# A change to a kernel

A Trainium2 kernel in raw Bass for eight cores. Each change is traced through the code before it is run; then its result is given, and at the end why.

## The inputs

From the reference program:

~~~python
kernel_name = 'mk_rec_standalone_d1_rec_r8_6b3016'
~~~

The reference program's inputs, by name, type and shape, before any split over the cores:

~~~text
r_x: float32 [512, 40, 64]
L0_rec_Wq0: float32 [128, 64]
L0_rec_Wk0: float32 [128, 64]
L0_rec_Wv0: float32 [128, 64]
L0_rec_Wr0: float32 [128, 64]
L0_rec_lnw0: float32 [128]
L0_rec_lnb0: float32 [128]
L0_rec_Wq1: float32 [128, 128]
L0_rec_Wk1: float32 [128, 128]
L0_rec_Wv1: float32 [128, 128]
L0_rec_Wr1: float32 [128, 128]
L0_rec_lnw1: float32 [128]
L0_rec_lnb1: float32 [128]
L0_rec_Wq2: float32 [128, 128]
L0_rec_Wk2: float32 [128, 128]
L0_rec_Wv2: float32 [128, 128]
L0_rec_Wr2: float32 [128, 128]
L0_rec_lnw2: float32 [128]
L0_rec_lnb2: float32 [128]
L0_rec_Wf: float32 [1, 5120]
L0_rec_bf: float32 [1]
~~~

## The kernel

This version passes the check below. Parts that the changes do not touch are left out, as marked.

~~~python
import concourse.bass as bass
from concourse import mybir
from contextlib import ExitStack
CORES = 8
B, F, E0, D, H, HD, LAYERS = 512, 40, 64, 128, 2, 64, 3
SAMPLES = B // CORES
Q, K, V, R = range(4)
SPT = 3
P = SPT * F
ROWS = -(-SAMPLES // SPT)
TILES = 4
STREAM_TILES = [3, 4, 4, 4, 4, 3]
STREAMS = len(STREAM_TILES)
STREAM_START = [sum(STREAM_TILES[:s]) for s in range(STREAMS)]
assert sum(STREAM_TILES) == ROWS and max(STREAM_TILES) == TILES
SPG = SPT * TILES
TOK = TILES * P
TH = TILES * H
UNITS = STREAMS * LAYERS
LAYER_WEIGHTS = {0: 1, 2: 2}
SCORES_WEIGHTS = {1: 1, 3: 2}
READ_OUT_SLOT = 3
WIDE = 128
PAD = P - F
X_BUFS, PAD_BUFS, NORM_BUFS = 4, 2, 4
EPS = 1e-5
W_SCALE = 64.0
P_SCALE = 64.0
S_SCALE = 1.0 / HD ** 0.5 / W_SCALE
def build(nc, x, w0_qk, w0_vr, w12, ln, read_out, out):
    f32 = mybir.dt.float32
    f16 = mybir.dt.float16
    ALU = mybir.AluOpType
    ACT = mybir.ActivationFunctionType
    AX = mybir.AxisListType
    ctx = ExitStack()
    with ctx:
        def sb(name, shape, dt=f32):
            return ctx.enter_context(nc.sbuf_tensor(name, shape, dt))
        def pb(name, banks=1):
            return ctx.enter_context(nc.psum_tensor(name, [128, banks * 512], f32))
        def sem(name):
            return ctx.enter_context(nc.semaphore(name))
        ident = sb("ident", [128, 128])
        centred = sb("centred", [128, 128])
        minus_ident = sb("minus_ident", [128, 128], f16)
        in_sample = sb("in_sample", [P, SPT])
        minus_half = sb("minus_half", [P, TILES])
        warm = sb("warm", [128, 1])
        zeros = sb("zeros", [128, 512], f16)
        w0_qk_in = sb("w0_qk_in", [D, 2, 2 * E0])
        w0_vr_in = sb("w0_vr_in", [2 * E0, 2 * D])
        w12_in = sb("w12_in", [D, LAYERS - 1, 4, D])
        ln_in = sb("ln_in", [D, 2, LAYERS - 1])
        affine = sb("affine", [D, LAYERS - 1, D])
        w_qk = sb("w_qk", [D, 2, D])
# ... lines 57 to 62 left out
        wf_sum = sb("wf_sum", [P, 1])
# ... lines 64 to 66 left out
        neg_bf = sb("neg_bf", [P, 1])
        x_t = sb("x_t", [2 * E0, ROWS * P])
        x0 = sb("x0", [2 * E0, STREAMS, TOK + WIDE - P], f16)
        x_hi = sb("x_hi", [D, X_BUFS, TOK + WIDE - P], f16)
        x_lo = sb("x_lo", [D, X_BUFS, TOK + WIDE - P], f16)
        q_hi = sb("q_hi", [D, PAD_BUFS, PAD + SPG * P], f16)
        q_lo = sb("q_lo", [D, PAD_BUFS, PAD + SPG * P], f16)
        y_hi = sb("y_hi", [D, H, TOK], f16)
        y_lo = sb("y_lo", [D, H, TOK], f16)
        v_hi = sb("v_hi", [P, 2, TILES, D], f16)
        v_lo = sb("v_lo", [P, 2, TILES, D], f16)
        smax = sb("smax", [P, TH])
        shifted = sb("shifted", [P, TH, F])
        expd = sb("expd", [P, 2, TH, F])
        ssum = sb("ssum", [P, TH])
        rsum = sb("rsum", [P, TH])
        rsum_own = sb("rsum_own", [P, 2, TH, SPT])
        probs = sb("probs", [P, TH, SPT, F])
        pt_hi = sb("pt_hi", [P, 2, TH, WIDE], f16)
        pt_lo = sb("pt_lo", [P, 2, TH, WIDE], f16)
        o_sb = sb("o_sb", [P, 2, TILES, D])
        stats = sb("stats", [P, 2, TILES, 6])
        mean_var = sb("mean_var", [P, NORM_BUFS, TILES, 2])
        var_eps = sb("var_eps", [P, 2, TILES])
        neg_mean = sb("neg_mean", [P, 2, TILES])
        rstd = sb("rstd", [P, NORM_BUFS, TILES])
        normed = sb("normed", [P, STREAMS, TILES, D])
        weighed = sb("weighed", [P, 2, TILES, D])
        dot_terms = sb("dot_terms", [P, 2, TILES, D])
        dots = sb("dots", [P, ROWS])
        centred_dots = sb("centred_dots", [P, ROWS])
        neg_z = sb("neg_z", [P, ROWS])
        e_y = sb("e_y", [ROWS, SPT])
        d_y = sb("d_y", [ROWS, SPT])
        y_out = sb("y_out", [ROWS, SPT])
        y_ps = pb("y_ps", H)
        vr_ps = pb("vr_ps", 2)
        pt_ps = pb("pt_ps", 2)
        s_ps, xt_ps = pb("s_ps"), pb("xt_ps")
        w_ps = xt_ps
        def a_view(l):
            if l == 0:
                return vr_ps[:].rearrange("p (h c) -> p h c", h=H)[:, :, 0:D]
            return w_ps[:, 0:H * D].rearrange("p (h d) -> p h d", h=H)
# ... lines 111 to 118 left out
        masks_built = sem("masks_built")
# ... lines 120 to 135 left out
        wf_ready = sem("wf_ready")
# ... lines 137 to 149 left out
        rsum_done = sem("rsum_done")
        rsum_own_done = sem("rsum_own_done")
        probs_done = [sem("probs_a_done"), sem("probs_b_done")]
        pt_ready = [sem("pta_ready"), sem("ptb_ready")]
        pt_hi_copied = [sem("pta_hi_copied"), sem("ptb_hi_copied")]
        pt_lo_copied = sem("pt_lo_copied")
        vr_ready = sem("vr_ready")
        v_hi_copied = sem("v_hi_copied")
        v_lo_copied = sem("v_lo_copied")
        o_ready = sem("o_ready")
        relu_done = sem("relu_done")
        stats_done = sem("stats_done")
        mean_var_done = sem("mean_var_done")
        var_eps_done = sem("var_eps_done")
        neg_mean_done = sem("neg_mean_done")
        rstd_done = sem("rstd_done")
        normed_done = sem("normed_done")
        weighed_done = sem("weighed_done")
        dots_done = sem("dots_done")
        dve_dots_done = sem("dve_dots_done")
        centred_done = sem("centred_done")
        z_done = sem("z_done")
        logits_ready = sem("logits_ready")
# ... lines 173 to 177 left out
        def layer(k):
            return k // STREAMS
        def stream(k):
            return k % STREAMS
        def exists(k):
            return 0 <= k < UNITS
        def last_layer(k):
            return layer(k) == LAYERS - 1
        def tiles(k):
            return STREAM_TILES[stream(k)]
        def over_slots(slot):
            for k in range(-1, UNITS + 2):
                slot(k)
        def pe_subtracts(k):
            return 1 < k < STREAMS
        def loaded_once(k):
            return k < 3
        def at_once(k):
            return layer(k) > 0 and k < UNITS - 1
        def first_inputs(k):
            return [n for n in (2 * k + 2, 2 * k + 3) if 0 <= n < STREAMS]
        def to_normalise(k):
            return [n for n in (k - 3, k - 2) if exists(n) and (n < UNITS - 2) == (n == k - 3)]
        def dve_dots(k):
            return tiles(k) if k == UNITS - 1 else 2
        def to_sum(k):
            return [n for n in (k - 4,) if k < UNITS and exists(n) and last_layer(n)]
        def to_centre(k):
            return [n for n in (k - 4,) if k < UNITS and exists(n) and last_layer(n)]
        def x_lo_wait(engine, k):
            if layer(k) == 0:
                engine.wait_ge(x0_lo_copied, k + 1)
            else:
                engine.wait_ge(x_lo_copied, k - STREAMS + 1)
        def x_of(buf, k):
            return buf[:, k % (STREAMS if layer(k) == 0 else X_BUFS), :]
        def x_columns(buf, k):
            return x_of(buf, k)[:, 0:tiles(k) * P]
        def x_tile(buf, k, t):
            return x_of(buf, k)[:, t * P:t * P + WIDE]
        def q_columns(buf, k):
            n = tiles(k) * SPT
            return buf[:, k % PAD_BUFS, PAD:PAD + n * P].rearrange("p (n w) -> p n w", w=P)[:, :, 0:F]
        def q_window(buf, k, n):
            at = PAD + n * P - n % SPT * F
            return buf[:, k % PAD_BUFS, at:at + WIDE]
        def by_sample(ap, n):
            return ap.rearrange("p (n f) -> p n f", n=n)
        def pt_view(k):
            nt = tiles(k)
            return pt_ps[0:P, :].rearrange("p (h c) -> p h c", h=2)[:, :, 0:nt * P].rearrange("p h (a f) -> p h a f", f=P)
        def vr_banks(k):
            return y_ps if k == UNITS - 1 else vr_ps
        def vr_view(n, k):
            nt = tiles(k)
            return vr_banks(k)[0:P, :].rearrange("p (t n d) -> p t n d", n=2, d=D)[:, 0:nt, n, :]
        x_loads = ((0, 1), (1, 2), (2, 3), (3, 4), (4, STREAMS))
        def x_part(k):
            return slice(0, E0) if loaded_once(k) else slice(0, 2 * E0)
        @block.sync
        def _(sp):
            def load_x(i):
                first, end = x_loads[i]
                stop = STREAM_START[end] if end < STREAMS else ROWS
                cols = slice(STREAM_START[first] * P, stop * P)
                sp.dma_start(x_t[x_part(first), cols], x[x_part(first), cols]).then_inc(x_loaded[i], 16)
            def load_w12(l):
                sp.dma_start(w12_in[:, l - 1, :, :].rearrange("p n d -> p (n d)"),
                             w12[:, (l - 1) * 4 * D:l * 4 * D]).then_inc(w12_loaded[l - 1], 16)
# ... lines 247 to 260 left out
        def _(pool):
            pool.memset(ident[:], 0.0).then_inc(masks_set, 1)
            pool.memset(in_sample[:], P_SCALE).then_inc(masks_set, 1)
            pool.memset(minus_half[:], -0.5).then_inc(masks_built, 1)
            pool.wait_ge(masks_set, 2)
            pool.affine_select(out=ident[:], in_=ident[:], compare_op=ALU.not_equal, fill=1.0, base=0,
                               pattern=[[-1, 128]], channel_multiplier=1).then_inc(masks_built, 1)
            pool.affine_select(out=in_sample[:], in_=in_sample[:], compare_op=ALU.is_ge, fill=0.0, base=0,
                               pattern=[[-F, SPT]], channel_multiplier=1).then_inc(masks_set, 1)
            pool.wait_ge(masks_set, 3)
            pool.affine_select(out=in_sample[:], in_=in_sample[:], compare_op=ALU.is_ge, fill=0.0, base=F - 1,
                               pattern=[[F, SPT]], channel_multiplier=-1).then_inc(masks_built, 1)
            pool.wait_ge(masks_built, 3)
            pool.affine_select(out=centred[:], in_=ident[:], compare_op=ALU.is_ge, fill=-1.0, base=D - 2,
                               pattern=[[0, 128]], channel_multiplier=-1).then_inc(masks_built, 1)
            pool.tensor_scalar(minus_ident[:], ident[:], -1.0, None, ALU.mult).then_inc(masks_built, 1)
            pool.memset(x_hi[:], 1.0).then_inc(x_hi_padded, 1)
            def copy_x0_lo(k):
                if k == 3:
                    pool.wait_ge(affine_built, 2 * (LAYERS - 1))
                if k == 4:
                    pool.wait_ge(probs_done[1], 1)
                pool.wait_ge(x0_lo_copied, k)
                pool.wait_ge(x_hi_copied, k + 1)
                at = STREAM_START[k] * P
                own = x_columns(x0, k)[E0:]
                pool.tensor_tensor(own, x_t[E0:, at:at + tiles(k) * P], own, ALU.subtract).then_inc(x0_lo_copied, 1)
                pool.wait_ge(x0_lo_copied, k + 1)
            def affine_matrices():
                pool.wait_ge(ln_loaded, 16)
                pool.wait_ge(masks_built, 4)
                for l in range(LAYERS - 1):
                    pool.tensor_scalar(affine[:, l, 0:D - 1], centred[:, 0:D - 1], ln_in[:, 0, l:l + 1], None, ALU.mult)\
                        .then_inc(affine_built, 1)
                    pool.tensor_copy(affine[:, l, D - 1:D], ln_in[:, 1, l:l + 1]).then_inc(affine_built, 1)
            def read_out_weights():
                pool.wait_ge(read_out_loaded, 16)
                wf, lnw, lnb = (read_out_in[:, n * D:(n + 1) * D] for n in range(3))
                pool.tensor_tensor(wf_scaled[:], wf, lnw, ALU.mult).then_inc(wf_step, 1)
                pool.tensor_tensor(wf_bias[:], wf, lnb, ALU.mult).then_inc(wf_step, 1)
                pool.wait_ge(wf_step, 2)
                pool.tensor_scalar(neg_wf_bias[:], wf_bias[:], -1.0, None, ALU.mult).then_inc(wf_step, 1)
                pool.tensor_scalar(neg_bf[:], read_out_in[:, 3 * D:], -1.0, None, ALU.mult).then_inc(wf_step, 1)
            def own_inverses(k):
                th = tiles(k) * H
                pool.wait_ge(rsum_done, k + 1)
                pool.tensor_tensor(rsum_own[:, k % 2, 0:th, :],
                                   rsum[:, 0:th].rearrange("p (a b) -> p a b", b=1).to_broadcast([P, th, SPT]),
                                   in_sample[:].rearrange("p (a b) -> p a b", a=1).to_broadcast([P, th, SPT]),
                                   ALU.mult).then_inc(rsum_own_done, 1)
            def normalise(k):
                nt = tiles(k)
# ... lines 313 to 341 left out
            def slot(k):
                one = k - 1
                if k == -1:
                    affine_matrices()
                if k < 1:
                    for n in first_inputs(k):
                        if not loaded_once(n):
                            copy_x0_lo(n)
                if exists(one):
                    own_inverses(one)
                    pool.wait_ge(rsum_own_done, one + 1)
                    normalise(one)
                if k == 1:
                    for n in first_inputs(k):
                        copy_x0_lo(n)
                if k == READ_OUT_SLOT:
                    read_out_weights()
                for n in to_normalise(k):
                    if last_layer(n) and dve_dots(n) < tiles(n):
                        weigh(n)
                    inverse_deviation(n)
                    if not last_layer(n):
                        apply_norm(n)
            over_slots(slot)
        @block.scalar
        def _(act):
# ... lines 368 to 371 left out
            def copy_x_hi(k):
                cols = tiles(k) * P
                if layer(k) == 0:
                    act.wait_ge(x_loaded[[i for i, (a, b) in enumerate(x_loads) if a <= k < b][0]], 16)
                    at = STREAM_START[k] * P
                    parts = x_part(k)
                    act.activation(x_columns(x0, k)[parts], x_t[parts, at:at + cols], ACT.Copy).then_inc(x_hi_copied, 1)
                else:
                    act.wait_ge(x_hi_padded, 1)
                    act.wait_ge(x_lo_padded, 1)
                    act.wait_ge(xt_ready, k - STREAMS + 1)
                    act.activation(x_columns(x_hi, k)[0:D - 1], xt_ps[0:D - 1, 0:cols], ACT.Copy).then_inc(x_hi_copied, 1)
            def spread(k):
# ... lines 385 to 391 left out
                for buf, q in ((x0, q_hi),) if layer(k) == 0 else ((x_hi, q_hi), (x_lo, q_lo)):
                    ins = act.activation(q_columns(q, k), by_sample(x_columns(buf, k), tiles(k) * SPT), ACT.Copy)
                ins.then_inc(q_done, 1)
            def a_high(l):
                act.wait_ge(a_ready, H * (l + 1))
                act.activation(a_hi[:, l, :, :], a_view(l), ACT.Copy, scale=W_SCALE).then_inc(a_hi_done, 1)
            def vr_weights_high(l):
                source = w0_vr_in[:] if l == 0 else w_ps[:, 2 * D:4 * D]
                if l == 0:
                    act.wait_ge(w0_loaded[1], 16)
                else:
                    act.wait_ge(layer_weights_ready, l)
                act.activation(vr_hi[:, l, :], source, ACT.Copy, scale=W_SCALE).then_inc(vr_hi_done, 1)
            def copy_qk(l):
                act.wait_ge(layer_weights_ready, l)
                act.activation(w_qk[:].rearrange("p n d -> p (n d)"), w_ps[:, 0:2 * D], ACT.Copy).then_inc(qk_copied, 1)
            def copy_y_hi(k, h):
                cols = tiles(k) * P
                act.wait_ge(y_ready, H * k + h + 1)
                if exists(k - 1):
                    act.wait_ge(scores_ready, k)
                act.activation(y_hi[:, h, 0:cols], y_ps[:, h * 512:h * 512 + cols], ACT.Copy).then_inc(y_hi_copied, 1)
            def copy_y0_lo(k):
                cols = tiles(k) * P
                act.wait_ge(y_low_ready, sum(pe_subtracts(n) for n in range(k + 1)))
                act.activation(y_lo[:, 0, 0:cols], y_ps[:, 0:cols], ACT.Copy).then_inc(y_lo_copied, 1)
            def exp(k):
                th = tiles(k) * H
                act.wait_ge(shift_done, k + 1)
                if exists(k - 2):
                    for done in probs_done:
                        act.wait_ge(done, k - 1)
                act.activation(expd[:, k % 2, 0:th, :], shifted[:, 0:th, :], ACT.Exp, scale=S_SCALE).then_inc(exp_done, 1)
            def copy_v_hi(k):
                act.wait_ge(vr_ready, k + 1)
                act.activation(v_hi[:, k % 2, 0:tiles(k), :], vr_view(0, k), ACT.Copy, scale=1.0 / P_SCALE)\
                    .then_inc(v_hi_copied, 1)
            def copy_pt_hi(k, half):
                nt = tiles(k)
                act.wait_ge(pt_ready[half], k + 1)
                if k == 0:
                    act.wait_ge(pt_padded, 2)
                act.activation(pt_hi[:, k % 2, half * nt:(half + 1) * nt, 0:P],
                               pt_view(k)[:, half, :, :], ACT.Copy)\
                    .then_inc(pt_hi_copied[half], 1)
            def relu(k, half):
                nt = tiles(k)
                of = slice(0, 2) if half == 0 else slice(2, nt)
                act.wait_ge(o_ready, 2 * k + half + 1)
                if exists(k - 2) and half == 0:
                    if last_layer(k - 2):
                        act.wait_ge(weighed_done, stream(k - 2) + 1)
                        act.wait_ge(dve_dots_done, stream(k - 2) + 1)
                    else:
                        act.wait_ge(normed_done, k - 1)
                act.activation(o_sb[:, k % 2, of, :], vr_view(1, k)[:, of, :], ACT.Relu).then_inc(relu_done, 1)
            def norm_terms(k):
                nt = tiles(k)
                act.wait_ge(mean_var_done, k + 1)
                if exists(k - 2):
                    act.wait_ge(rstd_done, k - 1)
                act.activation(var_eps[:, k % 2, 0:nt], mean_var[:, k % NORM_BUFS, 0:nt, 1], ACT.Copy, bias=EPS * W_SCALE ** 2)\
                    .then_inc(var_eps_done, 1)
                if not last_layer(k):
                    if exists(k - 2):
                        act.wait_ge(normed_done, k - 1)
                    act.activation(neg_mean[:, k % 2, 0:nt], mean_var[:, k % NORM_BUFS, 0:nt, 0], ACT.Copy, scale=-1.0).then_inc(neg_mean_done, 1)
            def sum_weighed(k):
                act.wait_ge(weighed_done, stream(k) + 1)
                for t in range(dve_dots(k), tiles(k)):
                    row = STREAM_START[stream(k)] + t
                    ins = act.activation(weighed[:, k % 2, t, :], weighed[:, k % 2, t, :], ACT.Copy,
                                         accum_out=dots[:, row:row + 1])
                ins.then_inc(dots_done, 1)
            def slot(k):
                now, after, one, two = k, k + 1, k - 1, k - 2
                if k == -1:
                    copy_x_hi(0)
                    a_high(0)
                    spread(0)
                if exists(two) and k < UNITS:
                    copy_v_hi(two)
                if k - 1 in SCORES_WEIGHTS:
                    a_high(SCORES_WEIGHTS[k - 1])
                for n in to_sum(k):
                    sum_weighed(n)
                if k == 0:
                    vr_weights_high(0)
                if k - 1 in LAYER_WEIGHTS:
                    copy_qk(LAYER_WEIGHTS[k - 1])
                    vr_weights_high(LAYER_WEIGHTS[k - 1])
                if exists(after) and after > 0:
                    spread(after)
                if exists(after):
                    copy_y_hi(after, 0)
                    copy_y_hi(after, 1)
                if k == -1:
                    copy_x_hi(1)
                if k == 0:
                    copy_x_hi(2)
                if k < UNITS:
                    for n in to_normalise(k):
                        norm_terms(n)
                if exists(now):
                    exp(now)
                if k == 0:
                    copy_x_hi(3)
                if k == 1:
                    copy_x_hi(4)
                    copy_x_hi(5)
# ... lines 502 to 507 left out
                if exists(after) and pe_subtracts(after):
                    copy_y0_lo(after)
                if exists(k + 2) and layer(k + 2) > 0:
                    copy_x_hi(k + 2)
                if exists(one) and k < UNITS:
                    copy_pt_hi(one, 0)
                    copy_pt_hi(one, 1)
                if k == UNITS - 1:
                    copy_v_hi(one)
                    sum_weighed(k - 3)
                    copy_v_hi(now)
                if k == UNITS:
                    sum_weighed(k - 3)
                    norm_terms(k - 3)
                    relu(one, 0)
                    relu(one, 1)
                    norm_terms(two)
                if k == UNITS + 1:
                    sum_weighed(k - 3)
                    norm_terms(two)
            over_slots(slot)
            act.wait_ge(logits_ready, 1)
            act.wait_ge(wf_step, 4)
            act.activation(e_y[:], s_ps[0:ROWS, 0:SPT], ACT.Exp, scale=1.0 / P_SCALE, bias=neg_bf[0:ROWS, :]).then_inc(y_exp, 1)
        @block.vector
        def _(dve):
            dve.memset(warm[:], 0.0).then_inc(warm_set, 1)
            dve.memset(zeros[:], 0.0).then_inc(zeros_set, 1)
            for s in range(STREAMS):
                dve.memset(x0[:, s, STREAM_TILES[s] * P:STREAM_TILES[s] * P + WIDE - P], 0.0).then_inc(x0_padded, 1)
            for part in (pt_hi, pt_lo):
                dve.memset(part[:, :, :, P:], 0.0).then_inc(pt_padded, 1)
            dve.memset(q_hi[:], 0.0).then_inc(q_hi_zeroed, 1)
            dve.memset(x_lo[:], 0.0).then_inc(x_lo_padded, 1)
            def zero_q_lo(n):
                dve.memset(q_lo[:, n, :], 0.0).then_inc(q_lo_zeroed, 1)
            def copy_x0_lo(k):
                at = STREAM_START[k] * P
                dve.wait_ge(x_hi_copied, k + 1)
                hi, lo = x_columns(x0, k)[0:E0], x_columns(x0, k)[E0:]
                dve.tensor_tensor(lo, x_t[0:E0, at:at + tiles(k) * P], hi, ALU.subtract).then_inc(x0_lo_copied, 1)
            def copy_x_lo(k):
                cols = tiles(k) * P
                dve.wait_ge(x_hi_copied, k + 1)
                dve.tensor_tensor(x_columns(x_lo, k)[0:D - 1], xt_ps[0:D - 1, 0:cols],
                                  x_columns(x_hi, k)[0:D - 1], ALU.subtract).then_inc(x_lo_copied, 1)
            def a_low(l):
                dve.wait_ge(a_hi_done, l + 1)
                dve.scalar_tensor_tensor(a_lo[:, l, :, :], a_view(l), W_SCALE, a_hi[:, l, :, :], ALU.mult, ALU.subtract)\
                    .then_inc(a_lo_done, 1)
            def vr_weights_low(l):
                source = w0_vr_in[:] if l == 0 else w_ps[:, 2 * D:4 * D]
                dve.wait_ge(vr_hi_done, l + 1)
                dve.scalar_tensor_tensor(vr_lo[:, l, :], source, W_SCALE, vr_hi[:, l, :], ALU.mult, ALU.subtract)\
                    .then_inc(vr_lo_done, 1)
            def copy_y_lo(k, first, end):
                cols = tiles(k) * P
                dve.wait_ge(y_hi_copied, H * k + end)
                dve.tensor_tensor(y_lo[:, first:end, 0:cols],
                                  y_ps[:].rearrange("p (h c) -> p h c", h=H)[:, first:end, 0:cols],
                                  y_hi[:, first:end, 0:cols], ALU.subtract).then_inc(y_lo_copied, end - first)
            def maxima(k):
                th = tiles(k) * H
# ... lines 571 to 573 left out
            def shift(k):
# ... lines 575 to 577 left out
                dve.tensor_tensor(shifted[:, 0:th, :], scores,
                                  smax[:, 0:th].rearrange("p (a b) -> p a b", b=1).to_broadcast([P, th, F]),
                                  ALU.subtract).then_inc(shift_done, 1)
            def sum_exps(k):
                th = tiles(k) * H
                dve.wait_ge(exp_done, k + 1)
                dve.tensor_reduce(ssum[:, 0:th], expd[:, k % 2, 0:th, :], AX.X, ALU.add).then_inc(sum_done, 1)
            def invert_sums(k):
                th = tiles(k) * H
                dve.wait_ge(sum_done, k + 1)
                if exists(k - 1):
                    dve.wait_ge(rsum_own_done, k)
                dve.reciprocal(rsum[:, 0:th], ssum[:, 0:th]).then_inc(rsum_done, 1)
            def copy_v_lo(k):
                nt = tiles(k)
                dve.wait_ge(v_hi_copied, k + 1)
                dve.scalar_tensor_tensor(v_lo[:, k % 2, 0:nt, :], vr_view(0, k), 1.0 / P_SCALE, v_hi[:, k % 2, 0:nt, :],
                                         ALU.mult, ALU.subtract).then_inc(v_lo_copied, 1)
            def copy_pt_lo(k, first, end):
                nt = tiles(k)
                lo, hi = (part[:, k % 2, 0:2 * nt, 0:P].rearrange("p (h a) f -> p h a f", h=2)[:, first:end, :, :]
                          for part in (pt_lo, pt_hi))
                for half in range(first, end):
                    dve.wait_ge(pt_hi_copied[half], k + 1)
                dve.tensor_tensor(lo, pt_view(k)[:, first:end, :, :], hi, ALU.subtract).then_inc(pt_lo_copied, end - first)
            def statistics(k):
                nt = tiles(k)
                for t in range(nt):
                    dve.wait_ge(relu_done, 2 * k + t // 2 + 1)
                    ins = dve.bn_stats(stats[:, k % 2, t, :], o_sb[:, k % 2, t, :])
                ins.then_inc(stats_done, 1)
            def sum_dots(k):
                dve.wait_ge(wf_step, 4)
                for t in range(dve_dots(k)):
                    row = STREAM_START[stream(k)] + t
                    ins = dve.scalar_tensor_tensor(dot_terms[:, k % 2, t, :], o_sb[:, k % 2, t, :], 1.0, wf_scaled[:],
                                                   ALU.mult, ALU.mult, accum_out=dots[:, row:row + 1])
                ins.then_inc(dve_dots_done, 1)
            def moments(k):
                nt = tiles(k)
                dve.wait_ge(stats_done, k + 1)
                if exists(k - NORM_BUFS) and not last_layer(k - NORM_BUFS):
                    dve.wait_ge(normed_done, k - NORM_BUFS + 1)
                for t in range(nt):
                    ins = dve.bn_aggr(mean_var[:, k % NORM_BUFS, t, :], stats[:, k % 2, t, :])
                ins.then_inc(mean_var_done, 1)
            def read_out_sums():
                dve.wait_ge(wf_step, 4)
                dve.tensor_reduce(wf_sum[:], wf_scaled[:], AX.X, ALU.add).then_inc(wf_ready, 1)
                dve.tensor_reduce(neg_wfb_sum[:], neg_wf_bias[:], AX.X, ALU.add).then_inc(wf_ready, 1)
            def rows_of(k):
                first = STREAM_START[stream(k)]
                return slice(first, first + tiles(k))
            def centre_dots(k):
                nt, s, rows = tiles(k), stream(k), rows_of(k)
                dve.wait_ge(mean_var_done, k + 1)
                dve.wait_ge(dve_dots_done, s + 1)
                if dve_dots(k) < nt:
                    dve.wait_ge(dots_done, s + 1)
                dve.wait_ge(wf_ready, 2)
                dve.scalar_tensor_tensor(centred_dots[:, rows], mean_var[:, k % NORM_BUFS, 0:nt, 0], wf_sum[:], dots[:, rows],
                                         ALU.mult, ALU.subtract).then_inc(centred_done, 1)
            def scale_dots(k):
                nt, s, rows = tiles(k), stream(k), rows_of(k)
                dve.wait_ge(centred_done, s + 1)
                dve.wait_ge(rstd_done, k + 1)
                dve.tensor_tensor(neg_z[:, rows], centred_dots[:, rows], rstd[:, k % NORM_BUFS, 0:nt], ALU.mult).then_inc(z_done, 1)
            def slot(k):
                now, after, one, two = k, k + 1, k - 1, k - 2
                if k == -1:
                    copy_x0_lo(0)
                    a_low(0)
                if exists(two) and k < UNITS:
                    copy_v_lo(two)
                if k - 1 in LAYER_WEIGHTS:
                    vr_weights_low(LAYER_WEIGHTS[k - 1])
                if k - 1 in SCORES_WEIGHTS:
# ... lines 655 to 674 left out
                if k in (1, 2):
                    zero_q_lo(k - 1)
                if exists(now):
                    sum_exps(now)
                if now == UNITS - 1:
                    invert_sums(now)
                if k == UNITS:
                    copy_pt_lo(one, 0, 1)
                    copy_pt_lo(one, 1, 2)
                    moments(k - 3)
                    sum_dots(k - 3)
                if exists(two):
                    statistics(two)
                if k == UNITS:
                    moments(two)
                if exists(two) and last_layer(two) and k < UNITS - 1:
                    sum_dots(two)
                if exists(now) and exists(after):
                    invert_sums(now)
                if exists(k + 2) and layer(k + 2) > 0:
                    copy_x_lo(k + 2)
                if exists(one) and k < UNITS:
                    if at_once(one):
                        copy_pt_lo(one, 0, 2)
                    else:
                        copy_pt_lo(one, 0, 1)
                        copy_pt_lo(one, 1, 2)
                if k == UNITS - 1:
                    copy_v_lo(one)
                    copy_v_lo(now)
                if k == UNITS + 1:
                    centre_dots(k - 5)
                    centre_dots(k - 4)
                    moments(two)
                    scale_dots(k - 5)
                    scale_dots(k - 4)
                    sum_dots(k - 3)
                    sum_dots(two)
                    centre_dots(k - 3)
                    centre_dots(two)
                    scale_dots(k - 3)
                    scale_dots(two)
            over_slots(slot)
            dve.wait_ge(y_exp, 1)
            dve.tensor_scalar(d_y[:], e_y[:], 1.0, None, ALU.add).then_inc(head_step, 1)
            dve.wait_ge(head_step, 1)
            dve.reciprocal(y_out[:], d_y[:]).then_inc(out_ready, 1)
        @block.tensor
        def _(pe):
            def warm_up(products):
                pe.wait_ge(zeros_set, 1)
                for _ in range(products):
                    pe.matmul(pt_ps[:, 0:512], zeros[:, 0:128], zeros[:], start=True, stop=True)
# ... lines 728 to 733 left out
            def affine_weights(l):
                pe.wait_ge(w12_loaded[l - 1], 16)
                pe.wait_ge(affine_built, 2 * l)
                pe.wait_ge(a_lo_done, l)
                w = w12_in[:, l - 1, :, :]
                for n in (Q, K):
                    pe.matmul(w_ps[:, n * D:(n + 1) * D], w[:, n, :], affine[:, l - 1, :], start=True, stop=True)
                pe.matmul(w_ps[:, 2 * D:4 * D], affine[:, l - 1, :], w[:, V:R + 1, :].rearrange("p n d -> p (n d)"),
                          start=True, stop=True).then_inc(layer_weights_ready, 1)
            def scores_weights(l):
                pe.wait_ge(qk_copied, l)
# ... lines 745 to 758 left out
            def project_keys(k):
                cols = tiles(k) * P
                l = layer(k)
                if k == 0:
                    pe.wait_ge(a_hi_done, 1)
                elif k % STREAMS == 0:
                    pe.wait_ge(a_lo_done, l + 1)
                pe.wait_ge(x_hi_copied, k + 1)
                x_lo_wait(pe, k)
                if k == 0:
                    for h in range(H):
                        pe.matmul(y_ps[:, h * 512:h * 512 + cols], a_hi[:, l, h, :], x_columns(x0, k), start=True, stop=False)
                    pe.wait_ge(a_lo_done, 1)
                    for h in range(H):
                        pe.matmul(y_ps[:, h * 512:h * 512 + cols], a_lo[:, l, h, :], x_columns(x0, k),
                                  start=False, stop=True).then_inc(y_ready, 1)
                    return
                for h in range(H):
                    if l == 0:
                        parts = ((a_hi[:, l, h, :], x_columns(x0, k)), (a_lo[:, l, h, :], x_columns(x0, k)))
                    else:
                        hi, lo = a_hi[:, l, h, :], a_lo[:, l, h, :]
                        parts = ((hi, x_columns(x_hi, k)), (lo, x_columns(x_hi, k)), (hi, x_columns(x_lo, k)))
                    for m, (a, xs) in enumerate(parts):
                        ins = pe.matmul(y_ps[:, h * 512:h * 512 + cols], a, xs, start=(m == 0), stop=(m == len(parts) - 1))
                    ins.then_inc(y_ready, 1)
            def subtract_y_high(k, h):
                cols = tiles(k) * P
                if k == 2:
                    pe.wait_ge(masks_built, 5)
                pe.wait_ge(y_hi_copied, H * k + h + 1)
                pe.matmul(y_ps[:, h * 512:h * 512 + cols], minus_ident[:], y_hi[:, h, 0:cols], start=False, stop=True,
                          skip_group_check=True).then_inc(y_low_ready, 1)
            def project_values(k):
                l = layer(k)
                if k % STREAMS == 0:
                    pe.wait_ge(vr_lo_done, l + 1)
                if k == 0:
                    pe.wait_ge(x0_padded, STREAMS)
                for t in range(tiles(k)):
                    if k == UNITS - 1 and t == 0:
                        pe.wait_ge(y_lo_copied, H * UNITS)
                    elif exists(k - 1) and t % 2 == 0 and k < UNITS - 1:
                        pe.wait_ge(relu_done, 2 * (k - 1) + t // 2 + 1)
                    if l == 0:
                        xs = x_tile(x0, k, t)
                        parts = ((xs, vr_hi[:, l, :]), (xs, vr_lo[:, l, :]))
                    else:
                        hi, lo = x_tile(x_hi, k, t), x_tile(x_lo, k, t)
                        parts = ((hi, vr_hi[:, l, :]), (hi, vr_lo[:, l, :]), (lo, vr_hi[:, l, :]))
                    for m, (xs, w) in enumerate(parts):
                        ins = pe.matmul(vr_banks(k)[:, t * 2 * D:(t + 1) * 2 * D], xs, w, start=(t % 2 == 0 and m == 0),
                                        stop=(m == len(parts) - 1), skip_group_check=True)
                ins.then_inc(vr_ready, 1)
            def scores(k):
                pe.wait_ge(y_hi_copied, H * (k + 1))
                pe.wait_ge(y_lo_copied, H * (k + 1))
                pe.wait_ge(q_done, k + 1)
                if exists(k - 1):
                    pe.wait_ge(shift_done, k)
                for t in range(tiles(k)):
                    for s in range(SPT):
                        n = t * SPT + s
                        hi, lo = (y[:, :, n * F:(n + 1) * F] for y in (y_hi, y_lo))
                        if layer(k) == 0:
                            xs = q_window(q_hi, k, n)
                            parts = ((xs, hi), (xs, lo))
                        else:
                            x_h, x_l = q_window(q_hi, k, n), q_window(q_lo, k, n)
                            parts = ((x_h, hi), (x_h, lo), (x_l, hi))
                        for m, (xs, y) in enumerate(parts):
                            ins = pe.matmul(s_ps[:, t * H * F:(t + 1) * H * F], xs, y,
                                            start=(s == 0 and m == 0), stop=(s == SPT - 1 and m == len(parts) - 1))
                ins.then_inc(scores_ready, 1)
            def transpose_probs(k):
                nt = tiles(k)
                if k == 0:
                    pe.wait_ge(masks_built, 4)
                for half in range(2):
                    pe.wait_ge(probs_done[half], k + 1)
                    if exists(k - 1):
                        pe.wait_ge(pt_lo_copied, 2 * k)
                    for a in range(nt):
                        ins = pe.transpose(pt_view(k)[:, half, a, :],
                                           probs[:, half * TILES + a, :, :].rearrange("p s f -> p (s f)"), ident[0:P, 0:P])
                    ins.then_inc(pt_ready[half], 1)
            def attend(k):
                nt = tiles(k)
                pe.wait_ge(v_hi_copied, k + 1)
                pe.wait_ge(v_lo_copied, k + 1)
                for a in range(2 * nt):
                    if a % nt == 0:
                        pe.wait_ge(pt_hi_copied[a // nt], k + 1)
                        pe.wait_ge(pt_lo_copied, 2 * k + (2 if at_once(k) else a // nt + 1))
                    t, h = a // H, a % H
                    d = slice(h * HD, (h + 1) * HD)
                    at = t * 2 * D + D + h * HD
                    for p, v in ((pt_hi, v_hi), (pt_hi, v_lo), (pt_lo, v_hi)):
                        ins = pe.matmul(vr_banks(k)[:, at:at + HD], p[:, k % 2, a, :], v[:, k % 2, t, d], start=False, stop=True, skip_group_check=True)
                    if a in (2 * H - 1, 2 * nt - 1):
                        ins.then_inc(o_ready, 1)
            def slot(k):
                now, after, one, two = k, k + 1, k - 1, k - 2
                if k == -1:
                    warm_up(3)
                    first_scores_weights()
                    warm_up(2)
                if exists(now):
                    scores(now)
                if exists(after):
                    project_keys(after)
                if k == -1:
                    warm_up(3)
                if exists(two) and k != UNITS:
                    attend(two)
                if exists(after) and pe_subtracts(after):
                    subtract_y_high(after, 0)
                if k + 2 >= STREAMS and exists(k + 2):
                    transpose_input(k + 2)
                if exists(one):
                    transpose_probs(one)
                if k == UNITS:
                    attend(two)
                if exists(one) and one != UNITS - 1:
                    project_values(one)
                if k == UNITS - 1:
                    project_values(now)
                if k in LAYER_WEIGHTS:
                    affine_weights(LAYER_WEIGHTS[k])
                if k in SCORES_WEIGHTS:
                    scores_weights(SCORES_WEIGHTS[k])
            over_slots(slot)
            pe.wait_ge(wf_ready, 2)
            to = s_ps[0:ROWS, 0:SPT]
            pe.matmul(to, neg_wfb_sum[:].to_broadcast([P, ROWS]), in_sample[:], start=True, stop=False)
            pe.wait_ge(z_done, STREAMS)
            pe.matmul(to, neg_z[:], in_sample[:], start=False, stop=True).then_inc(logits_ready, 1)
_PRE = "L0_rec_"
def kernel(**inputs):
    import numpy as _np
    import concourse.bacc as _bacc
    from concourse import mybir as _mybir
    from concourse.bass_utils import run_bass_kernel_spmd as _run
    def of(name, l):
        return _np.asarray(inputs[f"{_PRE}{name}{l}"])
    starts = [SPT * r for r in range(ROWS - 1)] + [SAMPLES - SPT]
    samples = _np.concatenate([_np.arange(r, r + SPT) for r in starts])
    x = _np.asarray(inputs["r_x"]).reshape(CORES, SAMPLES, F, E0)[:, samples]
    x = x.reshape(CORES, ROWS * P, E0).transpose(0, 2, 1)
    last = LAYERS - 1
    wf = _np.asarray(inputs[_PRE + "Wf"]).reshape(F, D)
    rows = [_np.broadcast_to(a, (P, a.shape[-1])) for a in (of("lnw", last), of("lnb", last), _np.asarray(inputs[_PRE + "bf"]))]
    shared = {
        "w0_qk": _np.concatenate([of(n, 0) for n in ("Wq", "Wq", "Wk", "Wk")], axis=1),
        "w0_vr": _np.concatenate([_np.concatenate([of(n, 0).T for n in ("Wv", "Wr")], axis=1)] * 2, axis=0),
        "w12": _np.concatenate([of(n, l).T for l in range(1, LAYERS) for n in ("Wq", "Wk", "Wv", "Wr")], axis=1),
        "ln": _np.stack([of(n, l) for n in ("lnw", "lnb") for l in range(last)], axis=1),
        "read_out": _np.concatenate([_np.concatenate([wf] * SPT, axis=0)] + rows, axis=1),
    }
    per_core = [{"x": _np.concatenate([x[c]] * 2, axis=0), **shared} for c in range(CORES)]
    per_core = [{"in_" + n: _np.ascontiguousarray(a) for n, a in arrays.items()} for arrays in per_core]
    nc = _bacc.Bacc("TRN2", target_bir_lowering=False, num_devices=CORES)
    args = [nc.dram_tensor(n, a.shape, _mybir.dt.from_np(a.dtype), kind="ExternalInput").ap() for n, a in per_core[0].items()]
    out = nc.dram_tensor("out_y", (ROWS, SPT), _mybir.dt.float32, kind="ExternalOutput").ap()
    build(nc, *args, out)
    r = _run(nc, per_core, core_ids=list(range(CORES)))
    kept = SPT * (ROWS - 1)
    y = [_np.concatenate([core["out_y"][:-1].reshape(kept, 1), core["out_y"][-1, kept - SAMPLES:].reshape(-1, 1)])
         for core in r.results]
    return _np.concatenate(y, axis=0)
~~~

## The check

Each version is built for the chip and then run in the instruction-level simulator with its race detector on. The run must end, and the outputs must be finite and agree with the reference within bounds. A version can fail by a data race, a semaphore race, a deadlock, NaN or inf, wrong values, a read of memory that it has not written, or a refusal by the build. The simulator fills memory that was never written with NaN and refuses most reads of bytes that still belong to an earlier tile.

## Change 1, to the kernel above

~~~diff
--- before.py
+++ after.py
@@ -22,7 +22,7 @@
 READ_OUT_SLOT = 3
 WIDE = 128
 PAD = P - F
-X_BUFS, PAD_BUFS, NORM_BUFS = 4, 2, 4
+X_BUFS, PAD_BUFS, NORM_BUFS, V_BUFS = 4, 2, 4, 3
 EPS = 1e-5
 W_SCALE = 64.0
 P_SCALE = 64.0
@@ -44,6 +44,7 @@
         ident = sb("ident", [128, 128])
         centred = sb("centred", [128, 128])
         minus_ident = sb("minus_ident", [128, 128], f16)
+        minus_scaled = sb("minus_scaled", [P, 128], f16)
         in_sample = sb("in_sample", [P, SPT])
         minus_half = sb("minus_half", [P, TILES])
         warm = sb("warm", [128, 1])
@@ -73,8 +74,8 @@
         q_lo = sb("q_lo", [D, PAD_BUFS, PAD + SPG * P], f16)
         y_hi = sb("y_hi", [D, H, TOK], f16)
         y_lo = sb("y_lo", [D, H, TOK], f16)
-        v_hi = sb("v_hi", [P, 2, TILES, D], f16)
-        v_lo = sb("v_lo", [P, 2, TILES, D], f16)
+        v_hi = sb("v_hi", [P, V_BUFS, TILES, D], f16)
+        v_lo = sb("v_lo", [P, V_BUFS, TILES, D], f16)
         smax = sb("smax", [P, TH])
         shifted = sb("shifted", [P, TH, F])
         expd = sb("expd", [P, 2, TH, F])
@@ -93,9 +94,9 @@
         normed = sb("normed", [P, STREAMS, TILES, D])
         weighed = sb("weighed", [P, 2, TILES, D])
         dot_terms = sb("dot_terms", [P, 2, TILES, D])
-        dots = sb("dots", [P, ROWS])
-        centred_dots = sb("centred_dots", [P, ROWS])
-        neg_z = sb("neg_z", [P, ROWS])
+        dots = sb("dots", [P, ROWS + 1])
+        centred_dots = sb("centred_dots", [P, ROWS + 1])
+        neg_z = sb("neg_z", [P, ROWS + 1])
         e_y = sb("e_y", [ROWS, SPT])
         d_y = sb("d_y", [ROWS, SPT])
         y_out = sb("y_out", [ROWS, SPT])
@@ -156,6 +157,9 @@
         vr_ready = sem("vr_ready")
         v_hi_copied = sem("v_hi_copied")
         v_lo_copied = sem("v_lo_copied")
+        v_low_ready = sem("v_low_ready")
+        end_v_lo_copied = sem("end_v_lo_copied")
+        dots_padded = sem("dots_padded")
         o_ready = sem("o_ready")
         relu_done = sem("relu_done")
         stats_done = sem("stats_done")
@@ -274,6 +278,7 @@
             pool.affine_select(out=centred[:], in_=ident[:], compare_op=ALU.is_ge, fill=-1.0, base=D - 2,
                                pattern=[[0, 128]], channel_multiplier=-1).then_inc(masks_built, 1)
             pool.tensor_scalar(minus_ident[:], ident[:], -1.0, None, ALU.mult).then_inc(masks_built, 1)
+            pool.tensor_scalar(minus_scaled[:], ident[0:P, :], -P_SCALE, None, ALU.mult).then_inc(masks_built, 1)
             pool.memset(x_hi[:], 1.0).then_inc(x_hi_padded, 1)
             def copy_x0_lo(k):
                 if k == 3:
@@ -423,9 +428,13 @@
                         act.wait_ge(done, k - 1)
                 act.activation(expd[:, k % 2, 0:th, :], shifted[:, 0:th, :], ACT.Exp, scale=S_SCALE).then_inc(exp_done, 1)
             def copy_v_hi(k):
-                act.wait_ge(vr_ready, k + 1)
-                act.activation(v_hi[:, k % 2, 0:tiles(k), :], vr_view(0, k), ACT.Copy, scale=1.0 / P_SCALE)\
+                act.wait_ge(vr_ready, {UNITS - 2: UNITS, UNITS - 1: UNITS - 1}.get(k, k + 1))
+                act.activation(v_hi[:, k % V_BUFS, 0:tiles(k), :], vr_view(0, k), ACT.Copy, scale=1.0 / P_SCALE)\
                     .then_inc(v_hi_copied, 1)
+            def copy_end_v_lo(k):
+                act.wait_ge(v_low_ready, UNITS - k)
+                act.activation(v_lo[:, k % V_BUFS, 0:tiles(k), :], vr_view(0, k), ACT.Copy, scale=1.0 / P_SCALE)\
+                    .then_inc(end_v_lo_copied, 1)
             def copy_pt_hi(k, half):
                 nt = tiles(k)
                 act.wait_ge(pt_ready[half], k + 1)
@@ -475,6 +484,8 @@
                     a_high(SCORES_WEIGHTS[k - 1])
                 for n in to_sum(k):
                     sum_weighed(n)
+                if k == UNITS - 1:
+                    copy_v_hi(now)
                 if k == 0:
                     vr_weights_high(0)
                 if k - 1 in LAYER_WEIGHTS:
@@ -489,6 +500,8 @@
                     copy_x_hi(1)
                 if k == 0:
                     copy_x_hi(2)
+                if k == UNITS - 1:
+                    copy_end_v_lo(now)
                 if k < UNITS:
                     for n in to_normalise(k):
                         norm_terms(n)
@@ -514,11 +527,11 @@
                     copy_pt_hi(one, 1)
                 if k == UNITS - 1:
                     copy_v_hi(one)
+                    copy_end_v_lo(one)
                     sum_weighed(k - 3)
-                    copy_v_hi(now)
+                    norm_terms(two)
                 if k == UNITS:
                     sum_weighed(k - 3)
-                    norm_terms(k - 3)
                     relu(one, 0)
                     relu(one, 1)
                     norm_terms(two)
@@ -538,6 +551,7 @@
             for part in (pt_hi, pt_lo):
                 dve.memset(part[:, :, :, P:], 0.0).then_inc(pt_padded, 1)
             dve.memset(q_hi[:], 0.0).then_inc(q_hi_zeroed, 1)
+            dve.memset(dots[:, ROWS:], 0.0).then_inc(dots_padded, 1)
             dve.memset(x_lo[:], 0.0).then_inc(x_lo_padded, 1)
             def zero_q_lo(n):
                 dve.memset(q_lo[:, n, :], 0.0).then_inc(q_lo_zeroed, 1)
@@ -591,7 +605,7 @@
             def copy_v_lo(k):
                 nt = tiles(k)
                 dve.wait_ge(v_hi_copied, k + 1)
-                dve.scalar_tensor_tensor(v_lo[:, k % 2, 0:nt, :], vr_view(0, k), 1.0 / P_SCALE, v_hi[:, k % 2, 0:nt, :],
+                dve.scalar_tensor_tensor(v_lo[:, k % V_BUFS, 0:nt, :], vr_view(0, k), 1.0 / P_SCALE, v_hi[:, k % V_BUFS, 0:nt, :],
                                          ALU.mult, ALU.subtract).then_inc(v_lo_copied, 1)
             def copy_pt_lo(k, first, end):
                 nt = tiles(k)
@@ -642,6 +656,23 @@
                 dve.wait_ge(centred_done, s + 1)
                 dve.wait_ge(rstd_done, k + 1)
                 dve.tensor_tensor(neg_z[:, rows], centred_dots[:, rows], rstd[:, k % NORM_BUFS, 0:nt], ALU.mult).then_inc(z_done, 1)
+            def pair_of(k, ap):
+                first = STREAM_START[stream(k)]
+                return ap[:, first:first + 2 * TILES].rearrange("p (n t) -> p n t", n=2)
+            def centre_pair(k):
+                at, s = k % NORM_BUFS, stream(k)
+                dve.wait_ge(mean_var_done, k + 2)
+                dve.wait_ge(dve_dots_done, s + 2)
+                dve.wait_ge(dots_done, min(s + 2, STREAMS - 1))
+                dve.wait_ge(wf_ready, 2)
+                dve.wait_ge(dots_padded, 1)
+                dve.scalar_tensor_tensor(pair_of(k, centred_dots), mean_var[:, at:at + 2, :, 0], wf_sum[:], pair_of(k, dots),
+                                         ALU.mult, ALU.subtract).then_inc(centred_done, 2)
+            def scale_pair(k):
+                at, s = k % NORM_BUFS, stream(k)
+                dve.wait_ge(centred_done, s + 2)
+                dve.wait_ge(rstd_done, k + 2)
+                dve.tensor_tensor(pair_of(k, neg_z), pair_of(k, centred_dots), rstd[:, at:at + 2, :], ALU.mult).then_inc(z_done, 2)
             def slot(k):
                 now, after, one, two = k, k + 1, k - 1, k - 2
                 if k == -1:
@@ -681,8 +712,6 @@
                 if k == UNITS:
                     copy_pt_lo(one, 0, 1)
                     copy_pt_lo(one, 1, 2)
-                    moments(k - 3)
-                    sum_dots(k - 3)
                 if exists(two):
                     statistics(two)
                 if k == UNITS:
@@ -700,20 +729,16 @@
                         copy_pt_lo(one, 0, 1)
                         copy_pt_lo(one, 1, 2)
                 if k == UNITS - 1:
-                    copy_v_lo(one)
-                    copy_v_lo(now)
+                    moments(two)
+                    sum_dots(two)
                 if k == UNITS + 1:
-                    centre_dots(k - 5)
-                    centre_dots(k - 4)
                     moments(two)
-                    scale_dots(k - 5)
-                    scale_dots(k - 4)
                     sum_dots(k - 3)
                     sum_dots(two)
-                    centre_dots(k - 3)
-                    centre_dots(two)
-                    scale_dots(k - 3)
-                    scale_dots(two)
+                    centre_pair(k - 5)
+                    scale_pair(k - 5)
+                    centre_pair(k - 3)
+                    scale_pair(k - 3)
             over_slots(slot)
             dve.wait_ge(y_exp, 1)
             dve.tensor_scalar(d_y[:], e_y[:], 1.0, None, ALU.add).then_inc(head_step, 1)
@@ -810,6 +835,15 @@
                         ins = pe.matmul(vr_banks(k)[:, t * 2 * D:(t + 1) * 2 * D], xs, w, start=(t % 2 == 0 and m == 0),
                                         stop=(m == len(parts) - 1), skip_group_check=True)
                 ins.then_inc(vr_ready, 1)
+            def subtract_v_high(k):
+                nt = tiles(k)
+                pe.wait_ge(masks_built, 6)
+                pe.wait_ge(v_hi_copied, {UNITS - 2: UNITS, UNITS - 1: UNITS - 1}[k])
+                for t in range(0, nt, 2):
+                    end = min(t + 2, nt)
+                    to = vr_banks(k)[:].rearrange("p (t n d) -> p t n d", n=2, d=D)[:, t:end, 0, :]
+                    ins = pe.matmul(to, minus_scaled[:], v_hi[:, k % V_BUFS, t:end, :], start=False, stop=True, skip_group_check=True)
+                ins.then_inc(v_low_ready, 1)
             def scores(k):
                 pe.wait_ge(y_hi_copied, H * (k + 1))
                 pe.wait_ge(y_lo_copied, H * (k + 1))
@@ -844,8 +878,11 @@
                     ins.then_inc(pt_ready[half], 1)
             def attend(k):
                 nt = tiles(k)
-                pe.wait_ge(v_hi_copied, k + 1)
-                pe.wait_ge(v_lo_copied, k + 1)
+                if k < UNITS - 2:
+                    pe.wait_ge(v_hi_copied, k + 1)
+                    pe.wait_ge(v_lo_copied, k + 1)
+                else:
+                    pe.wait_ge(end_v_lo_copied, UNITS - k)
                 for a in range(2 * nt):
                     if a % nt == 0:
                         pe.wait_ge(pt_hi_copied[a // nt], k + 1)
@@ -854,7 +891,7 @@
                     d = slice(h * HD, (h + 1) * HD)
                     at = t * 2 * D + D + h * HD
                     for p, v in ((pt_hi, v_hi), (pt_hi, v_lo), (pt_lo, v_hi)):
-                        ins = pe.matmul(vr_banks(k)[:, at:at + HD], p[:, k % 2, a, :], v[:, k % 2, t, d], start=False, stop=True, skip_group_check=True)
+                        ins = pe.matmul(vr_banks(k)[:, at:at + HD], p[:, k % 2, a, :], v[:, k % V_BUFS, t, d], start=False, stop=True, skip_group_check=True)
                     if a in (2 * H - 1, 2 * nt - 1):
                         ins.then_inc(o_ready, 1)
             def slot(k):
@@ -869,8 +906,12 @@
                     project_keys(after)
                 if k == -1:
                     warm_up(3)
+                if k == UNITS - 1:
+                    project_values(now)
                 if exists(two) and k != UNITS:
                     attend(two)
+                if k == UNITS - 1:
+                    subtract_v_high(now)
                 if exists(after) and pe_subtracts(after):
                     subtract_y_high(after, 0)
                 if k + 2 >= STREAMS and exists(k + 2):
@@ -882,7 +923,7 @@
                 if exists(one) and one != UNITS - 1:
                     project_values(one)
                 if k == UNITS - 1:
-                    project_values(now)
+                    subtract_v_high(one)
                 if k in LAYER_WEIGHTS:
                     affine_weights(LAYER_WEIGHTS[k])
                 if k in SCORES_WEIGHTS:
@@ -892,7 +933,7 @@
             to = s_ps[0:ROWS, 0:SPT]
             pe.matmul(to, neg_wfb_sum[:].to_broadcast([P, ROWS]), in_sample[:], start=True, stop=False)
             pe.wait_ge(z_done, STREAMS)
-            pe.matmul(to, neg_z[:], in_sample[:], start=False, stop=True).then_inc(logits_ready, 1)
+            pe.matmul(to, neg_z[:, 0:ROWS], in_sample[:], start=False, stop=True).then_inc(logits_ready, 1)
 _PRE = "L0_rec_"
 def kernel(**inputs):
     import numpy as _np
~~~

### Trace

1. The hunks in order, without judgement.
 - `V_BUFS = 3`; a new `minus_scaled [P,128]` f16; `v_hi`/`v_lo` grow from 2 to 3 slots.
 - `dots`, `centred_dots` and `neg_z` get 23 columns. New semaphores: `v_low_ready`, `end_v_lo_copied`, `dots_padded`.
 - Pool: builds `minus_scaled`, a sixth `masks_built`.
 - ACT: `copy_v_hi` has a remapped wait; `copy_end_v_lo` is new. Slot 17 order changes and `norm_terms(15)` moves from slot 18 to 17.
 - DVE: memset of the `dots` pad column. `moments(15)` and `sum_dots(15)` move from slot 18 to 17; `copy_v_lo(16)` and `copy_v_lo(17)` are removed. `centre_pair`/`scale_pair` replace four centre and four scale calls.
 - PE: `subtract_v_high` is new; `attend` waits differently for units 16 and 17. `project_values(17)` moves ahead of `attend(15)` and so ahead of `project_values(16)`. The final matmul reads `neg_z[:, 0:ROWS]`.

2. Space and `minus_scaled`. Growth is 2048 bytes for v, 256 for `minus_scaled` and 12 for the columns, all per partition; the visible tensors total roughly half of SBUF, so no sum is needed. Pool reads `ident[0:P, :]` after `pool.wait_ge(masks_built, 3)`, so `ident` is final. Each Q7 core reads partitions it wrote itself. Increments come from one engine: minus_half, ident, in_sample, centred, minus_ident, minus_scaled give 1 to 6. Old waits for 3, 4 and 5 sit below the new one. The PE waits for 6. -64 is exact in f16.

3. Counts with swapped units, UNITS = 18. Does any wait meet the wrong increment? PE issues `project_values` for 0..15, then 17, then 16, so `vr_ready` is 16, 17, 18.
 - `copy_v_hi(15)` waits 16, `copy_v_hi(17)` waits 17 and `copy_v_hi(16)` waits 18.
 - ACT issues 15, 17, 16, so `v_hi_copied` is 16, 17, 18; `subtract_v_high(17)` waits 17 and `(16)` waits 18.
 - `v_low_ready` and `end_v_lo_copied` rise to 1 for unit 17 and 2 for unit 16, matching `UNITS - k`.
 - DVE `copy_v_lo` now ends at unit 15, giving 16; `attend(15)` is the last to ask, for 16.
 Each semaphore has one incrementing engine whose order fits the counts.

4. `subtract_v_high`. Output `to` is [128, 2, 128] (one tile for unit 17's last pair). The stationary operand is [120,128], the moving one [120, 2, 128] f16. Tiles t and t+1 lie in one 2 KiB bank, columns 0–127 and 256–383. `project_values` begins each bank with `start=(t % 2 == 0 and m == 0)` and writes every column, so the bits are set. By the Trainium skill's PSUM page, a matmul without `first_mm` then accumulates. The result is ps − 64·v_hi, and the copy with `scale=1.0 / P_SCALE` yields what `copy_v_lo` computed. Columns 120–127 of `minus_scaled` are zero, so output partitions 120–127 gain zero. The R columns are untouched and keep their bits for `attend`. Values agree.

5. Bank ordering. Unit 17 uses `y_ps`. Could `project_values(17)` overwrite keys still being read? `scores(17)` precedes it on PE and waits `y_lo_copied` 36; `project_values` repeats the wait. ACT's y_hi reads precede those DVE copies by semaphore. ACT reads `y_ps` in `copy_v_hi(17)` after `vr_ready` 17; the next PE write there waits for that copy. `copy_end_v_lo(17)` follows the subtraction, and `attend(17)` waits `end_v_lo_copied` 1. For unit 16 in `vr_ps` the same chain ends with `attend(16)` waiting for 2. In between PE writes other banks. `project_values(16)` still waits `relu_done` 31 and 32, and `attend(15)` has waited for the V copies of unit 15. No collision.

6. V slots. Unit 17 takes slot 2, last used by unit 14. `attend(14)` is in PE slot 16, ahead of `project_values(17)`. The TensorE page says matmuls start and complete in order, so `vr_ready` 17 implies those reads are done. Unit 16 takes slot 1, last read by `attend(13)`. Unit 15, live during the early write of unit 17, is in slot 0. With two slots 15 and 17 would have met; with three they do not. The dropped `v_hi_copied` wait in `attend` is covered by PE's own waits of 17 and 18 in `subtract_v_high`.

7. Deadlock in slot 17. PE: scores(17), project_values(17), attend(15), subtract(17), transpose(16), project_values(16), subtract(16). ACT: copy_v_hi(15), sum_weighed(13), copy_v_hi(17), copy_end_v_lo(17), norm_terms(14), exp(17), left-out lines, copy_pt_hi(16), copy_v_hi(16), copy_end_v_lo(16), sum_weighed(14), norm_terms(15).
 - attend(15) needs copy_v_hi(15) and DVE copy_v_lo(15), both at the head of their slots, and pt copies from slot 16.
 - subtract(17) needs copy_v_hi(17), which needs project_values(17), earlier on PE, and weigh(13) from Pool slot 16.
 - Transpose(16) needs Pool's normalise(16), from earlier softmax work.
 - project_values(16) needs relu(15). Its ACT line is left out (502–507 are the candidates); no ACT wait printed before them needs project_values(16).
 - copy_v_hi(16) follows copy_pt_hi(16), whose transposes precede project_values(16).
 The order is acyclic as printed.

8. The moved statistics. `moments(15)` comes after `statistics(15)` and `copy_pt_lo(16)` in DVE slot 17, and waits `normed_done` 12, from Pool slot 14. `norm_terms(15)` ends ACT slot 17, waiting `mean_var_done` 16 and `rstd_done` 14; ACT has by then issued everything DVE needs. Pool still handles unit 15 in slot 18, since `to_normalise(18)` gives 15 and 16. `relu(17, 0)` needs `dve_dots_done` 4, now met in slot 17. `stats` slot 1 is rewritten by `statistics(17)` later on the same queue, after relu(17), which waits for `sum_dots(15)`, issued after `moments(15)`. Order of units stays 14, 15, 16, 17.

9. The pairs. k=14: columns 7–14, slots 2 and 3, four tiles each. k=16: columns 15–22, slots 0 and 1. Unit 17 has three tiles, so is tile 3 of slot 1 unwritten? Unit 13 had four tiles in slot 1, so `mean_var` holds an old finite value. `rstd` there comes from `inverse_deviation(13)`, whose body is left out; the full tile range of 13 was needed by its own scaling. `dots` column 22 is memset to 0 and waited by `dots_padded`. Column 22 of `neg_z` is then dropped by `0:ROWS`. Operands are [120,2,4] SBUF views, legal on VectorE.

10. Pair counts. Units 12 and 13 must be centred in the left-out part of the DVE slot, as `to_centre(16)` and `to_centre(17)` suggest; they bring `centred_done` and `z_done` to 2. Pairs bring 4, then 6: `s + 2` is 4 and 6, and PE waits 6. `dots_done` is 4 for pair 14; for pair 16 it is min(6,5)=5, because unit 17 sums on DVE alone. ACT issues sum_weighed for 12 to 16, five increments. `rstd_done` 16 and 18 are reached.

11. Weighing. No fault was found on the printed lines. The riskiest new access is ACT's early write of `v_hi` slot 2 for unit 17, closed by `vr_ready` 17 and `% V_BUFS`; next is the stale tile 3 of unit 13, closed by the discarded column. The left-out slot lines keep some doubt. The forecast is a pass.

Verdict before the run: it passes the check (chance of passing: 86 in 100).

### Result

The version passed the check. It also gave the right result on a Trainium2 chip.

## Why change 1 passed

A near version failed with a data race:

~~~text
RaceCondition: Single-core race (core 0)
WRITE(v_hi) without proper synchronization with prior op READ(v_hi) which is DVE instruction #290, but this WRITE is only synchronized with DVE instructions through #280.
Prior Instruction I-1544 : DVE TensorScalarPtr wait:S[v_hi_copied]>=16 out=[dt.float16@v_lo_set+512:[[1024, 120], [1, 512]]] in=[dt.float32@vr_ps_set:[[1024, 120], [256, 4], [1, 128]], 0.015625, dt.float16@v_hi_set+512:[[1024, 120], [1, 512]]] op0=AluOpType.mult reverse0=False op1=AluOpType.subtract reverse1=False apply_transpose=False is_tensor_scalar_addr=False is_scalar_tensor_tensor=True is_tensor_tensor_scan=False negate_second_output=False  update:S[v_lo_copied]++1
[cut]
~~~

From that version to this one:

~~~diff
--- before.py
+++ after.py
@@ -23,5 +23,5 @@
 WIDE = 128
 PAD = P - F
-X_BUFS, PAD_BUFS, NORM_BUFS = 4, 2, 4
+X_BUFS, PAD_BUFS, NORM_BUFS, V_BUFS = 4, 2, 4, 3
 EPS = 1e-5
 W_SCALE = 64.0
@@ -75,6 +75,6 @@
         y_hi = sb("y_hi", [D, H, TOK], f16)
         y_lo = sb("y_lo", [D, H, TOK], f16)
-        v_hi = sb("v_hi", [P, 2, TILES, D], f16)
-        v_lo = sb("v_lo", [P, 2, TILES, D], f16)
+        v_hi = sb("v_hi", [P, V_BUFS, TILES, D], f16)
+        v_lo = sb("v_lo", [P, V_BUFS, TILES, D], f16)
         smax = sb("smax", [P, TH])
         shifted = sb("shifted", [P, TH, F])
@@ -430,9 +430,9 @@
             def copy_v_hi(k):
                 act.wait_ge(vr_ready, {UNITS - 2: UNITS, UNITS - 1: UNITS - 1}.get(k, k + 1))
-                act.activation(v_hi[:, k % 2, 0:tiles(k), :], vr_view(0, k), ACT.Copy, scale=1.0 / P_SCALE)\
+                act.activation(v_hi[:, k % V_BUFS, 0:tiles(k), :], vr_view(0, k), ACT.Copy, scale=1.0 / P_SCALE)\
                     .then_inc(v_hi_copied, 1)
             def copy_end_v_lo(k):
                 act.wait_ge(v_low_ready, UNITS - k)
-                act.activation(v_lo[:, k % 2, 0:tiles(k), :], vr_view(0, k), ACT.Copy, scale=1.0 / P_SCALE)\
+                act.activation(v_lo[:, k % V_BUFS, 0:tiles(k), :], vr_view(0, k), ACT.Copy, scale=1.0 / P_SCALE)\
                     .then_inc(end_v_lo_copied, 1)
             def copy_pt_hi(k, half):
@@ -606,5 +606,5 @@
                 nt = tiles(k)
                 dve.wait_ge(v_hi_copied, k + 1)
-                dve.scalar_tensor_tensor(v_lo[:, k % 2, 0:nt, :], vr_view(0, k), 1.0 / P_SCALE, v_hi[:, k % 2, 0:nt, :],
+                dve.scalar_tensor_tensor(v_lo[:, k % V_BUFS, 0:nt, :], vr_view(0, k), 1.0 / P_SCALE, v_hi[:, k % V_BUFS, 0:nt, :],
                                          ALU.mult, ALU.subtract).then_inc(v_lo_copied, 1)
             def copy_pt_lo(k, first, end):
@@ -843,5 +843,5 @@
                     end = min(t + 2, nt)
                     to = vr_banks(k)[:].rearrange("p (t n d) -> p t n d", n=2, d=D)[:, t:end, 0, :]
-                    ins = pe.matmul(to, minus_scaled[:], v_hi[:, k % 2, t:end, :], start=False, stop=True, skip_group_check=True)
+                    ins = pe.matmul(to, minus_scaled[:], v_hi[:, k % V_BUFS, t:end, :], start=False, stop=True, skip_group_check=True)
                 ins.then_inc(v_low_ready, 1)
             def scores(k):
@@ -892,5 +892,5 @@
                     at = t * 2 * D + D + h * HD
                     for p, v in ((pt_hi, v_hi), (pt_hi, v_lo), (pt_lo, v_hi)):
-                        ins = pe.matmul(vr_banks(k)[:, at:at + HD], p[:, k % 2, a, :], v[:, k % 2, t, d], start=False, stop=True, skip_group_check=True)
+                        ins = pe.matmul(vr_banks(k)[:, at:at + HD], p[:, k % 2, a, :], v[:, k % V_BUFS, t, d], start=False, stop=True, skip_group_check=True)
                     if a in (2 * H - 1, 2 * nt - 1):
                         ins.then_inc(o_ready, 1)
~~~

The riskiest place is ACT's early `copy_v_hi(now)` for unit 17. It waits only for `vr_ready` 17, and PE now issues `project_values(17)` before `attend(15)`. That wait therefore says nothing about unit 15's readers.

The near version used `k % 2`, so units 15 and 17 shared slot 1. The message gives the read: DVE `TensorScalarPtr`, I-1544, waiting `v_hi_copied` >= 16, input `v_hi` at +512 in a row of 1024. With `TILES * D` = 512 that is `copy_v_lo(15)` reading slot 1. The message does not name the write, but on the printed lines only `copy_v_hi` writes `v_hi`, and after unit 15 only `copy_v_hi(17)` writes slot 1, since unit 16 takes slot 0. PE's reads in `attend(15)` were exposed likewise by the code, though the message names only DVE.

With `V_BUFS` = 3, unit 15 uses slot 0 and unit 17 slot 2. Slot 2's previous owner is unit 14: `attend(14)` waits for `v_lo_copied` 15, so DVE's read is finished, and it precedes `project_values(17)` on PE. The Trainium skill says matmuls complete in program order, so `vr_ready` 17 covers both readers.

In the kernel before the change two slots sufficed: `project_values(17)` followed `attend(15)`, which waited for `v_lo_copied` 16. The rule comes from the code: a slot that other engines read may be rewritten only behind a wait that covers all these readers.

The trace in hindsight. The forecast was right. Step 6 decided it: it saw that two slots would have made units 15 and 17 meet, and that three do not. It closed PE's reads of slot 2; the DVE read by `copy_v_lo(14)`, the kind the near version raced on, is closed by `attend(14)`'s `v_lo_copied` wait, which the step left unnamed. Step 7 rested on left-out ACT lines for relu(15), step 8 on unseen lines for the unit order, step 9 on `inverse_deviation`, and step 10 on left-out calls that centre units 12 and 13. The pass settles the cycle, the counts and unit 17's discarded fourth tile as far as the check sees; the chip run also gave the right result.

To carry over. When a producer is moved ahead of an older unit's consumer, recount which units share each buffer slot, and check that the writer's wait covers every reader of the old slot on each engine, not only the matmul that uses it.
